# A change to a kernel

A Trainium2 kernel in raw Bass. Each change is traced through the code before it is run; then its result is given, and at the end why.

## The inputs

From the reference program:

~~~python
kernel_name = 'mk_gnn_ffn_d1_gnn_r32_cb6c92'
~~~

The reference program's inputs, by name, type and shape:

~~~text
x: float32 [3125, 256]
src: int32 [50000]
dst: int32 [50000]
edge_attr_64: float32 [50000, 64]
L0_gnn_W: float32 [256, 256]
L0_gnn_W_e: float32 [64, 256]
L0_gnn_att_src: float32 [8, 32]
L0_gnn_att_dst: float32 [8, 32]
L0_gnn_att_edge: float32 [8, 32]
L0_gnn_bias: float32 [256]
L0_gnn_gamma: float32 [256]
L0_gnn_beta: float32 [256]
L0_ffn_Wg: float32 [256, 8]
L0_ffn_bg: float32 [8]
L0_ffn_W1: float32 [8, 256, 1024]
L0_ffn_b1: float32 [8, 1024]
L0_ffn_W2: float32 [8, 1024, 256]
L0_ffn_b2: float32 [8, 256]
~~~

## The kernel

This version passes the check below. Parts that the changes do not touch are left out, as marked.

~~~python
import concourse.bass as bass
from concourse import mybir
from contextlib import ExitStack
F32 = mybir.dt.float32
BF16 = mybir.dt.bfloat16
I32 = mybir.dt.int32
U32 = mybir.dt.uint32
ALU = mybir.AluOpType
ACT = mybir.ActivationFunctionType
AX = mybir.AxisListType
ENG = mybir.EngineType
P = 128
BIG = 1.0e30
DMA = 16
class Step:
    def __init__(self, j, off):
        self.j, self.off, self.slot = j, off, off % 2
    def times(self, k, plus=0):
        return k * self.off + plus if self.j is None else self.j * (2 * k) + (k * self.off + plus)
    def uses(self, k):
        n = self.off // 2 + 1
        return k * n if self.j is None else self.j * k + k * n
    def next(self):
        return Step(self.j, self.off + 1)
class Counts:
# ... lines 26 to 30 left out
    def start(self, engine, which):
        for name in self.names[which]:
            engine.sem_inc(self.sems[name], 1)
    def wait(self, engine, name, value):
        engine.wait_ge(self.sems[name], value + 1)
def load_row(nc, engine, row, highest):
    return nc.values_load_multi_w_load_instructions(row, engines=[engine], min_val=0, max_val=highest)[1]
def two_step_loop(engine, steps, body):
    with engine.Fori(0, steps // 2) as j:
        body(Step(j, 0))
        body(Step(j, 1))
    if steps % 2:
        body(Step(None, steps - 1))
def build(nc, x, edges, edge_attr, W, W_e, att_src, att_dst, att_edge, g_bias, g_gamma, g_beta,
          Wg, bg, W1, b1, W2, b2, out):
    N, D = x.shape
    E, EDIM = edge_attr.shape
    HEADS, C = att_src.shape
    NX, _, HID = W1.shape
    KD = D // P
    KH = HID // P
    NT = -(-N // P)
    LAST = N - (NT - 1) * P
    CW = C + 1
    TW = HEADS * CW
# ... lines 56 to 62 stand in the diff
    SLOPE = 0.2
    assert GH == P and N > (NT - 1) * P and XS % 2 == 0
    table = nc.dram_tensor("node_table", (N, TW), F32).ap()
    slots_in = nc.dram_tensor("slots_in", ((XS + 2) * P, D), F32).ap()
    slots_out = nc.dram_tensor("slots_out", (XS * P, D), F32).ap()
    top = ExitStack()
# ... lines 69 to 74 left out
    with top:
        X = sb("X", [P, NT, D])
# ... lines 77 to 80 left out
        before = sb("before", [P, P])
# ... lines 82 to 84 left out
        iota_p = sb("iota_p", [P, 1])
# ... lines 86 to 88 left out
        eps = sb("eps", [P, 1])
# ... lines 90 to 98 left out
        with graph:
# ... lines 100 to 109 left out
            with prep:
# ... lines 111 to 128 left out
                first = ps("first", [P, GT])
# ... lines 130 to 157 left out
                with nc.Block() as block:
                    @block.sync
                    def _(sp):
                        sp.dma_start(dsti[:, :], edges[1, :].rearrange("(p f) -> p f", f=400)).then_inc(dst_in, DMA)
                        sp.wait_ge(consts, 1)
                        sp.dma_start(X[:, 0:NT - 1, :], x[0:(NT - 1) * P, :].rearrange("(t p) d -> p t d", p=P)
                                     ).then_inc(x_in, DMA)
                        sp.dma_start(X[0:LAST, NT - 1, :], x[(NT - 1) * P:N, :]).then_inc(x_in, DMA)
# ... lines 166 to 169 left out
                        for i in range(P // EDIM):
                            sp.dma_start(We[i * EDIM:(i + 1) * EDIM, :], W_e).then_inc(w_in, DMA)
# ... lines 172 to 174 left out
                        for t in range(NT):
                            rows = P if t < NT - 1 else LAST
                            sp.wait_ge(xp_copied, t + 1)
                            sp.dma_start(table[t * P:t * P + rows, :], TB[0:rows, t % 2, :]
                                         ).then_inc(table_out[t % 2], DMA)
                        for i in range(2):
                            sp.wait_ge(table_out[i], len(range(i, NT, 2)) * DMA)
                        sp.wait_ge(zero_set, 1)
# ... lines 183 to 188 left out
                        sp.wait_ge(zeros_out, -(-(XS + 2) // 8) * DMA)
# ... lines 190 to 213 left out
                    def _(dve):
# ... lines 215 to 224 left out
                        dve.sem_inc(counts_done, 1)
# ... lines 226 to 234 left out
                        for k in range(KD):
                            for i in range(2):
# ... lines 237 to 240 left out
                                link(nc.vector.tensor_reduce(dst, fold[:, i, k, :].rearrange("p (h c) -> p h c", c=C),
                                                             axis=AX.X, op=ALU.add))
                        link(nc.vector.tensor_tensor(fold[:, 2, 0, :], We[:, :], attb[:, 2, :], ALU.mult))
                        link(nc.vector.memset(We8[:, :, :], 0.0))
                        for i in range(P // EDIM):
                            half = slice(i * EDIM, (i + 1) * EDIM)
                            link(nc.vector.tensor_reduce(We8[half, i, :], fold[half, 2, 0, :].rearrange("p (h c) -> p h c", c=C),
                                                         axis=AX.X, op=ALU.add))
                        dve.sem_inc(folded, 1)
                        dve.wait_ge(std_done, 1)
                        link(nc.vector.reciprocal(rstd[:, :], rstd[:, :]))
                        for t in range(NT):
                            nc.vector.tensor_scalar(XN[:, t, :], X[:, t, :], mv[:, t, 0:1], rstd[:, t:t + 1],
                                                    ALU.subtract, ALU.mult).then_inc(xn_done, 1)
# ... lines 255 to 260 left out
                        dve.sem_inc(tiles_in, 1)
# ... lines 262 to 275 left out
                        dve.sem_inc(masks_done, 1)
# ... lines 277 to 300 left out
                    def _(act):
                        act.wait_ge(consts, 3)
                        act.wait_ge(var_done, 1)
                        nc.scalar.activation(rstd[:, :], mv[:, :, 1], ACT.Sqrt, bias=eps[:, :]).then_inc(std_done, 1)
                        for t in range(NT):
# ... lines 306 to 314 left out
                            nc.scalar.copy(TB[:, t % 2, :], pY[t % 2][:, 0:TW]).then_inc(xp_copied, 1)
# ... lines 316 to 345 left out
            with edge:
                es = lambda name, shape, dt=F32: sb(name, shape, dt, edge)
                two = range(2)
                SDi = [es(f"SDi{i}", [2 * G, P], I32) for i in two]
                SDf = es("SDf", [P, P])
                AT = es("AT", [P, G, EDIM])
                ATT = es("ATT", [P, G // 2, P])
                srcI = [es(f"srcI{i}", [P, G], I32) for i in two]
                dloc = es("dloc", [P, G])
                dst8 = es("dst8", [P, G, HEADS])
                OH = es("OH", [P, G, P])
                OHb = [es(f"OHb{i}", [P, G, P], BF16) for i in two]
                OHT = [es(f"OHT{i}", [P, G, P], BF16) for i in two]
                gath = [es(f"gath{i}", [P, G, TW]) for i in two]
# ... lines 360 to 367 left out
                endp = es("endp", [P, 4, G, HEADS], BF16)
# ... lines 369 to 371 left out
                penR = [es(f"penR{i}", [P, HEADS, G]) for i in two]
                mF = es("mF", [P, HEADS, G + 1])
                mR = es("mR", [P, HEADS, G])
                F = es("F", [P, HEADS, G + 1])
                R = es("R", [P, HEADS, G])
                M = es("M", [P, HEADS, G])
                Mp = es("Mp", [P, 3, HEADS, G], BF16)
                Mrest = es("Mrest", [P, HEADS, G])
# ... lines 380 to 385 stand in the diff
                pC = [pb(f"pC{i}", [P, 512], F32, edge) for i in two]
                es_ = lambda name: sem(name, edge)
                sd_landed = [es_(f"sd_landed{i}") for i in two]
                attr_landed = es_("attr_landed")
                g_landed = [es_(f"g_landed{i}") for i in two]
                S = Counts(es_,
                           sp="fetch_begun",
                           pool="gather_begun",
                           dve="init sd_taken src_ready dloc_ready dst_ready oh_ready dt_copied steps_done end_ready "
                               "pen_ready logit_sum alpha_ready scanned runend_ready end0_ready endr_ready end1_ready "
                               "ends_ready absent_ready mt_ready mr_ready f_done r_done max_ready mp0_ready mpr_ready "
                               "mp1_ready mp_ready diff_ready carry_ready sarg0_ready sarg_ready arg_ready weighted "
                               "acc_done rescaled",
                           act="turned_copied pens_ready oh_wide sc_ready ea_ready",
# ... lines 400 to 405 stand in the diff
                        def fetch(q, first):
                            rows = load_row(nc, ENG.SP, edge_row[0:1, bass.ds(q.times(G), G)], E - P)
                            if not first:
# ... lines 409 to 434 stand in the diff
                    def _(dve):
                        v = nc.vector
                        def when(name, value):
                            S.wait(dve, name, value)
                        S.start(dve, "dve")
                        v.memset(SDf[:, :], 0.0)
                        for i in two:
# ... lines 442 to 449 left out
                        def ids_to_float(q):
                            dve.wait_ge(sd_landed[q.slot], q.uses(G * DMA))
                            when("sd_turned", q.times(1))
                            v.tensor_copy(SDf[0:2 * G, :], SDi[q.slot][:, :]).then_inc(S["sd_taken"], 1)
                        def ids_by_edge(q):
                            when("sd_turned", q.times(1, 1))
                            ids = pA[q.slot][:, 0:2 * G].rearrange("p (t two) -> p t two", two=2)
                            v.tensor_copy(srcI[q.slot][:, :], ids[:, :, 0]).then_inc(S["src_ready"], 1)
                            v.tensor_tensor(dloc[:, :], ids[:, :, 1], geo[:, bass.ds(q.times(G), G)], ALU.subtract
# ... lines 459 to 591 stand in the diff
                            if not first:
# ... lines 593 to 629 stand in the diff
                        def when(name, value):
                            S.wait(pe, name, value)
                        def turn_ids(q):
                            when("sd_taken", q.times(1, 1))
                            nc.tensor.transpose(pA[q.slot][:, 0:P], SDf[:, :], ident[:, :]
                                                ).then_inc(S["sd_turned"], 1)
                        def fill(q, f, first):
                            if not (first and f < 2):
# ... lines 638 to 648 left out
                            last.then_inc(S["turned"], 1)
                        def turn_attr(q, first):
                            pe.wait_ge(attr_landed, q.times(G * DMA, G * DMA))
                            for f in range(2):
                                fill(q, f, first)
                        def turn_one_hot(q, first):
                            when("oh_ready", q.times(1, 1))
                            for f in range(2, FILLS):
                                fill(q, f, first)
                        def logits(q):
                            offs = load_row(nc, ENG.PE, ad_off[0:1, bass.ds(q.times(G), G)], (NT - 1) * HEADS)
                            when("dst_ready", q.times(1, 1))
                            when("turned_copied", q.times(FILLS, FILLS))
                            for t in range(0, G, 2):
                                nc.tensor.matmul(pA[q.slot][:, P + t * HEADS:P + (t + 2) * HEADS], ATT[:, t // 2, :],
                                                 We8[:, :, :].rearrange("p a h -> p (a h)"),
                                                 start=(t == 0), stop=False)
                            for t in range(G):
                                for i in range(3):
                                    last = nc.tensor.matmul(pA[q.slot][:, P + t * HEADS:P + (t + 1) * HEADS],
                                                            OHT[q.slot][:, t, :],
                                                            AD3[:, i, bass.ds(offs[t], HEADS)],
                                                            start=False, stop=(t == G - 1 and i == 2))
                            last.then_inc(S["logits_done"], 1)
# ... lines 673 to 691 stand in the diff
                                                 start=(t == 0), stop=False)
                                nc.tensor.matmul(m_out[:, 0, t, :], OHb[q.slot][:, t, :], endp[:, 1, t, :],
                                                 start=False, stop=False)
# ... lines 695 to 702 stand in the diff
                                                            OHT[q.slot][:, t, :], Mp[:, i, :, t],
# ... lines 704 to 724 stand in the diff
            ls = lambda name, shape, dt=F32: sb(name, shape, dt, late)
            b1_b = ls("b1_b", [P, NX * HID])
            b2_b = ls("b2_b", [P, NX * D])
            pos_i = ls("pos_i", [P, 2, NT], I32)
            w_top = ls("w_top", [P, 2, NT])
# ... lines 730 to 734 left out
            with route:
# ... lines 736 to 785 left out
                with nc.Block() as block:
                    @block.sync
                    def _(sp):
                        for b, a in ((bias_b, g_bias), (gamma_b, g_gamma), (beta_b, g_beta)):
                            sp.dma_start(b[:, :], a.partition_broadcast(P)).then_inc(affine_in, DMA)
                        sp.dma_start(Wg_s[:, :, :], Wg.rearrange("(k p) e -> p k e", p=P)).then_inc(gate_in, DMA)
                        sp.dma_start(bg_b[:, :], bg.partition_broadcast(P)).then_inc(gate_in, DMA)
# ... lines 793 to 797 left out
                    def _(pool):
# ... lines 799 to 806 left out
                        for t in range(NT):
                            for k in range(2):
                                nc.gpsimd.indirect_dma_start(
                                    out=slots_in[:, :],
                                    out_offset=bass.IndirectOffsetOnAxis(ap=pos_i[:, k, t:t + 1], axis=0),
# ... lines 812 to 815 left out
                    def _(dve):
# ... lines 817 to 823 left out
                        def norm_stats(done):
# ... lines 825 to 829 left out
                            last.then_inc(done, 1)
# ... lines 831 to 866 left out
                        for t in range(NT):
                            v.tensor_scalar(XN[:, t, :], Y[:, t, :], mv[:, t, 0:1], rstd[:, t:t + 1],
                                            ALU.subtract, ALU.mult).then_inc(z_done, 1)
# ... lines 870 to 902 left out
                        dve.sem_inc(sel_done, 1)
# ... lines 904 to 936 left out
                        dve.sem_inc(pos_done, 1)
# ... lines 938 to 961 left out
                    def _(act):
                        act.wait_ge(var1, 1)
                        nc.scalar.activation(rstd[:, :], mv[:, :, 1], ACT.Sqrt, bias=eps[:, :]).then_inc(std1, 1)
                        act.wait_ge(var2, 1)
                        nc.scalar.activation(rstd[:, :], mv[:, :, 1], ACT.Sqrt, bias=eps[:, :]).then_inc(std2, 1)
# ... lines 967 to 1000 left out
            with ffn:
                fs = lambda name, shape, dt=F32: sb(name, shape, dt, ffn)
                two = range(2)
# ... lines 1004 to 1020 left out
                with nc.Block() as block:
                    @block.sync
                    def _(sp):
                        def fetch(i, first):
                            row = sp.snap(i.times(P))
                            if not first:
                                T.wait(sp, "z_turned", i.times(1, -1))
                            sp.dma_start(Z[i.slot][:, :], slots_in[bass.ds(row, P), :]
                                         ).then_inc(z_landed[i.slot], DMA)
# ... lines 1030 to 1033 left out
                    def _(pool):
                        T.start(pool, "pool")
                        for e in range(2, NX):
                            done = pool.value_load(t_end[0:1, e - 2:e - 1], min_val=0, max_val=XS)
# ... lines 1038 to 1057 left out
                        def step(i):
                            if i.slot == 0:
                                nc.scalar.activation(warm[:, :], iota_p[:, :], ACT.Gelu)
                            T.wait(act, "h_turned", i.times(1, 1))
                            for k in two:
                                last = nc.scalar.copy(HT[i.slot][:, 4 * k:4 * k + 4, :],
                                                      pTh[k][:, :].rearrange("p (a b) -> p a b", b=P))
                            last.then_inc(T["h_copied"], 1)
                            gelu(i.next(), False)
                            store(i)
# ... lines 1068 to 1091 left out
                        def step(i):
                            off = dve.value_load(biases_flat[0:1, bass.ds(i.times(4, 1), 1)],
                                                 min_val=0, max_val=(NX - 1) * D)
                            bias(i.next(), False)
                            z_copy(i.next().next())
                            T.wait(dve, "down_done", i.times(1, 1))
                            dve.wait_ge(y_out[i.slot], i.uses(DMA))
                            v.tensor_tensor(Yo[i.slot][:, :], pY2[:, 0:D], b2_b[:, bass.ds(off, D)], ALU.add
                                            ).then_inc(T["y_ready"], 1)
# ... lines 1101 to 1212 left out
~~~

## The check

Each version is built for the chip and then run in the instruction-level simulator with its race detector on. The run must end, and the outputs must be finite and agree with the reference within bounds. A version can fail by a data race, a semaphore race, a deadlock, NaN or inf, wrong values, a read of memory that it has not written, or a refusal by the build. The simulator fills memory that was never written with NaN and refuses most reads of bytes that still belong to an earlier tile. The race detector takes semaphore waits and drains, with what follows from them, as order. Queue order serves between TensorE's matmuls and transposes, except in the row-tile case below; on another engine it does not order a compute instruction's write after an earlier compute instruction's read, whatever the distance. It also counts as data races, when nothing orders them, two engines on one PSUM bank and 32-partition quadrant, reads included; two matmuls from different row tiles of one tiling mode into one bank and quadrant; and two Pool instructions in which different Q7 cores both read or both write the same 16 partitions, the cores being counted from each operand's start partition. A wait on an engine's compute instruction covers its earlier compute instructions. Most reads of SBUF or PSUM bytes last written under another tensor's name are refused, padding included.

## Change 1, to the kernel above

~~~diff
--- before.py
+++ after.py
@@ -56,7 +56,7 @@
     G = 16
     GROUPS = -(-((E - 1) // P + 1 + NT) // G)
     TILES = GROUPS * G
-    GT = TILES + G
+    GT = TILES + 3 * G
     GH = G * HEADS
     XS = (2 * N + NX * (P - 1)) // P
     EPS = 1e-5
@@ -380,6 +380,7 @@
                 sarg = es("sarg", [P, HEADS])
                 sc = es("sc", [P, HEADS])
                 arg = es("arg", [P, G, HEADS])
+                warm_exp = es("warm_exp", [P, 1])
                 pA = [pb(f"pA{i}", [P, 512], F32, edge) for i in two]
                 pB = pb("pB", [P, 512], F32, edge)
                 pT = [pb(f"pT{i}", [P, 1024], BF16, edge) for i in two]
@@ -400,6 +401,7 @@
                            pe="sd_turned turned logits_done dt_turned alpha_turned ends_turned segmax_done "
                               "shift_done agg_done")
                 FILLS = 2 + 2
+                q0, q1, q2 = Step(None, 0), Step(None, 1), Step(None, 2)
                 with nc.Block() as block:
                     @block.sync
                     def _(sp):
@@ -409,26 +411,37 @@
                                 S.wait(sp, "turned", q.times(FILLS, 2 - FILLS))
                                 sp.sem_inc(S["fetch_begun"], 1)
                             for t in range(G):
-                                e0 = rows[t]
-                                sp.dma_start(SDi[q.slot][2 * t:2 * t + 2, :], edges[:, bass.ds(e0, P)]
+                                sp.dma_start(SDi[q.slot][2 * t:2 * t + 2, :], edges[:, bass.ds(rows[t], P)]
                                              ).then_inc(sd_landed[q.slot], DMA)
-                                sp.dma_start(AT[:, t, :], edge_attr[bass.ds(e0, P), :]
+                            for t in range(G):
+                                sp.dma_start(AT[:, t, :], edge_attr[bass.ds(rows[t], P), :]
                                              ).then_inc(attr_landed, DMA)
                         S.start(sp, "sp")
-                        fetch(Step(None, 0), True)
-                        two_step_loop(sp, GROUPS, lambda q: fetch(q.next(), False))
+                        fetch(q0, True)
+                        fetch(q1, False)
+                        fetch(q2, False)
+                        two_step_loop(sp, GROUPS, lambda q: fetch(q.next().next().next(), False))
                     @block.gpsimd
                     def _(pool):
-                        def gather(q):
+                        def gather(q, t):
+                            nc.gpsimd.indirect_dma_start(
+                                out=gath[q.slot][:, t, :], out_offset=None, in_=table[:, :],
+                                in_offset=bass.IndirectOffsetOnAxis(ap=srcI[q.slot][:, t:t + 1], axis=0),
+                            ).then_inc(g_landed[q.slot], DMA)
+                        def step(q):
+                            nx2 = q.next().next()
+                            S.wait(pool, "src_ready", nx2.times(1, 1))
+                            for t in range(0, G, 2):
+                                S.wait(pool, "agg_done", q.times(G, t + 2))
+                                pool.sem_inc(S["gather_begun"], 1)
+                                gather(nx2, t)
+                                gather(nx2, t + 1)
+                        S.start(pool, "pool")
+                        for q in (q0, q1):
                             S.wait(pool, "src_ready", q.times(1, 1))
-                            pool.sem_inc(S["gather_begun"], 1)
                             for t in range(G):
-                                nc.gpsimd.indirect_dma_start(
-                                    out=gath[q.slot][:, t, :], out_offset=None, in_=table[:, :],
-                                    in_offset=bass.IndirectOffsetOnAxis(ap=srcI[q.slot][:, t:t + 1], axis=0),
-                                ).then_inc(g_landed[q.slot], DMA)
-                        S.start(pool, "pool")
-                        two_step_loop(pool, GROUPS, gather)
+                                gather(q, t)
+                        two_step_loop(pool, GROUPS, step)
                     def flat(a):
                         return a.rearrange("p a b -> p (a b)")
                     @block.vector
@@ -459,133 +472,211 @@
                                             ).then_inc(S["dloc_ready"], 1)
                             v.tensor_copy(dst8[:, :, :], ids[:, :, 1].unsqueeze(2).broadcast_to([P, G, HEADS])
                                           ).then_inc(S["dst_ready"], 1)
-                        def one_hot(q):
+                        def one_hot(q, first=False):
                             when("dloc_ready", q.times(1, 1))
+                            if not first:
+                                when("oh_wide", q.times(4, -4))
                             v.tensor_tensor(OHb[q.slot][:, :, :],
                                             iota_row[:, :].unsqueeze(1).broadcast_to([P, G, P]),
                                             dloc[:, :].unsqueeze(2).broadcast_to([P, G, P]), ALU.is_equal
                                             ).then_inc(S["oh_ready"], 1)
-                        def segments(q):
+                        def segments_turned(q):
                             when("dt_turned", q.times(1, 1))
                             v.tensor_copy(dT[:, :], pA[q.slot][:, P + GH:P + GH + P]
                                           ).then_inc(S["dt_copied"], 1)
+                        def segments_step(q):
                             when("dt_copied", q.times(1, 1))
                             v.tensor_tensor(step_[:, 1:P], dT[:, 1:P], dT[:, 0:P - 1], ALU.subtract
                                             ).then_inc(S["steps_done"], 1)
+                        def segments_marks(q):
                             when("steps_done", q.times(1, 1))
                             v.tensor_scalar(seg_end[q.slot][:, 0:P - 1], step_[:, 1:P], 0.0, None, ALU.not_equal
                                             ).then_inc(S["end_ready"], 1)
                             v.tensor_scalar(seg_pen[q.slot][:, 1:P], step_[:, 1:P], 0.0, -BIG, ALU.not_equal,
                                             ALU.mult).then_inc(S["pen_ready"], 1)
-                        def step(q):
-                            nx = q.next()
-                            done = q.times(1, 1)
+                        def logits_sum(q):
                             dve.wait_ge(g_landed[q.slot], q.uses(G * DMA))
-                            when("logits_done", done)
-                            g4 = gath[q.slot][:, :, :].rearrange("p t (h c) -> p t h c", c=CW)
+                            when("logits_done", q.times(1, 1))
                             v.tensor_tensor(al0[:, :, :], pA[q.slot][:, P:P + GH].rearrange(
-                                "p (t h) -> p t h", h=HEADS), g4[:, :, :, C], ALU.add).then_inc(S["logit_sum"], 1)
-                            ids_to_float(nx)
-                            when("logit_sum", done)
+                                "p (t h) -> p t h", h=HEADS), gath4[q.slot][:, :, :, C], ALU.add
+                                            ).then_inc(S["logit_sum"], 1)
+                        def leaky(q):
+                            when("logit_sum", q.times(1, 1))
                             v.scalar_tensor_tensor(al[:, :, :], al0[:, :, :], SLOPE, al0[:, :, :], ALU.mult, ALU.max
                                                    ).then_inc(S["alpha_ready"], 1)
-                            ids_by_edge(nx)
-                            when("alpha_turned", done)
-                            when("pen_ready", done)
+                        def scan_runs(q):
+                            when("alpha_turned", q.times(1, 1))
+                            when("pen_ready", q.times(1, 1))
                             v.tensor_tensor_scan(run[:, :], seg_pen[q.slot][:, :], pB[:, 0:P], -BIG, ALU.add, ALU.max
                                                  ).then_inc(S["scanned"], 1)
-                            when("scanned", done)
+                        def keep_ends(q):
+                            when("scanned", q.times(1, 1))
                             v.tensor_tensor(runend[:, :], run[:, :], seg_end[q.slot][:, :], ALU.mult
                                             ).then_inc(S["runend_ready"], 1)
-                            one_hot(nx)
-                            when("ends_turned", done)
-                            part = [endp[:, i, :, :].rearrange("p t h -> p (t h)") for i in range(4)]
+                        part = [endp[:, i, :, :].rearrange("p t h -> p (t h)") for i in range(4)]
+                        def end_part0(q):
+                            when("ends_turned", q.times(1, 1))
                             v.tensor_copy(part[0], pB[:, P:2 * P]).then_inc(S["end0_ready"], 1)
                             v.tensor_copy(part[3], pB[:, 2 * P:3 * P])
-                            when("end0_ready", done)
+                        def end_rest(q):
+                            when("end0_ready", q.times(1, 1))
                             v.tensor_tensor(rest[:, :], pB[:, P:2 * P], part[0], ALU.subtract
                                             ).then_inc(S["endr_ready"], 1)
-                            when("endr_ready", done)
+                        def end_part1(q):
+                            when("endr_ready", q.times(1, 1))
                             v.tensor_copy(part[1], rest[:, :]).then_inc(S["end1_ready"], 1)
-                            when("end1_ready", done)
+                        def end_part2(q):
+                            when("end1_ready", q.times(1, 1))
                             v.tensor_tensor(part[2], rest[:, :], part[1], ALU.subtract
                                             ).then_inc(S["ends_ready"], 1)
-                            when("segmax_done", done)
+                        def tile_absent(q):
+                            when("segmax_done", q.times(1, 1))
                             v.tensor_scalar(absent[:, :, :], pB[:, GH:2 * GH].rearrange("p (t h) -> p t h", h=HEADS),
                                             BIG, -BIG, ALU.mult, ALU.add).then_inc(S["absent_ready"], 1)
-                            when("absent_ready", done)
+                        def tile_max(q):
+                            when("absent_ready", q.times(1, 1))
                             when("carry_ready", q.times(1))
                             v.tensor_tensor(mF[:, :, 1:G + 1], pB[:, 0:GH].rearrange("p (t h) -> p h t", h=HEADS),
                                             absent[:, :, :].rearrange("p t h -> p h t"), ALU.add
                                             ).then_inc(S["mt_ready"], 1)
-                            when("mt_ready", done)
-                            when("pens_ready", done)
+                        def scan_forward(q):
+                            when("mt_ready", q.times(1, 1))
+                            when("pens_ready", q.times(1, 1))
                             v.tensor_copy(mR[:, :, :], mF[:, :, 1:G + 1]).then_inc(S["mr_ready"], 1)
                             v.tensor_tensor_scan(flat(F[:, :, :]), flat(penF[q.slot][:, :, :]), flat(mF[:, :, :]),
                                                  -BIG, ALU.add, ALU.max).then_inc(S["f_done"], 1)
-                            when("mr_ready", done)
+                        def scan_back(q):
+                            when("mr_ready", q.times(1, 1))
                             v.tensor_tensor_scan(flat(R[:, :, :])[:, ::-1], flat(penR[q.slot][:, :, :])[:, ::-1],
                                                  flat(mR[:, :, :])[:, ::-1], -BIG, ALU.add, ALU.max
                                                  ).then_inc(S["r_done"], 1)
-                            when("r_done", done)
-                            when("f_done", done)
+                        def bin_max(q):
+                            when("r_done", q.times(1, 1))
+                            when("f_done", q.times(1, 1))
                             v.tensor_tensor(M[:, :, :], F[:, :, 1:G + 1], R[:, :, :], ALU.max
                                             ).then_inc(S["max_ready"], 1)
-                            when("max_ready", done)
+                        def max_part0(q):
+                            when("max_ready", q.times(1, 1))
                             v.tensor_copy(Mp[:, 0, :, :], M[:, :, :]).then_inc(S["mp0_ready"], 1)
                             v.tensor_tensor(sarg[:, :], mF[:, :, 0], M[:, :, 0], ALU.subtract
                                             ).then_inc(S["sarg0_ready"], 1)
-                            when("mp0_ready", done)
+                        def max_rest(q):
+                            when("mp0_ready", q.times(1, 1))
                             v.tensor_tensor(Mrest[:, :, :], M[:, :, :], Mp[:, 0, :, :], ALU.subtract
                                             ).then_inc(S["mpr_ready"], 1)
-                            when("sarg0_ready", done)
+                            when("sarg0_ready", q.times(1, 1))
                             v.tensor_copy(mF[:, :, 0], M[:, :, G - 1]).then_inc(S["carry_ready"], 1)
-                            when("mpr_ready", done)
+                        def max_part1(q):
+                            when("mpr_ready", q.times(1, 1))
                             v.tensor_copy(Mp[:, 1, :, :], Mrest[:, :, :]).then_inc(S["mp1_ready"], 1)
-                            when("mp1_ready", done)
+                        def max_part2(q):
+                            when("mp1_ready", q.times(1, 1))
                             v.tensor_tensor(Mp[:, 2, :, :], Mrest[:, :, :], Mp[:, 1, :, :], ALU.subtract
                                             ).then_inc(S["mp_ready"], 1)
                             when("sc_ready", q.times(1))
                             v.tensor_scalar(sarg[:, :], sarg[:, :], penb[:, bass.ds(q.times(G), 1)], None, ALU.add
                                             ).then_inc(S["sarg_ready"], 1)
-                            when("shift_done", done)
+                        def exponents(q):
+                            when("shift_done", q.times(1, 1))
                             v.tensor_tensor(arg[:, :, :], al[:, :, :],
                                             pB[:, 3 * P:3 * P + GH].rearrange("p (t h) -> p t h", h=HEADS),
                                             ALU.subtract).then_inc(S["diff_ready"], 1)
-                            when("diff_ready", done)
+                        def keep_low(q):
+                            when("diff_ready", q.times(1, 1))
                             v.tensor_scalar_min(arg[:, :, :], arg[:, :, :], 0.0).then_inc(S["arg_ready"], 1)
+                        def step(q):
+                            nx = q.next()
+                            nx2 = nx.next()
+                            nx3 = nx2.next()
+                            g4 = gath4[q.slot]
                             offs = load_row(nc, ENG.DVE, acc_off[0:1, bass.ds(q.times(G), G)], (NT - 1) * TW)
-                            when("sc_ready", done)
-                            when("acc_done", q.times(G))
                             head = acc[:, bass.ds(offs[0], TW)].rearrange("p (h c) -> p h c", c=CW)
-                            v.tensor_tensor(head, head, sc[:, :].unsqueeze(2).broadcast_to([P, HEADS, CW]), ALU.mult
-                                            ).then_inc(S["rescaled"], 1)
-                            when("ea_ready", done)
                             def weigh(t):
-                                v.tensor_tensor(g4[:, t, :, 0:C], g4[:, t, :, 0:C],
-                                                g4[:, t, :, C].unsqueeze(2).broadcast_to([P, HEADS, C]), ALU.mult
-                                                ).then_inc(S["weighted"], 1)
-                            weigh(0)
-                            weigh(1)
-                            for t in range(G):
-                                if t + 2 < G:
-                                    weigh(t + 2)
+                                v.tensor_tensor(g4[:, t:t + 2, :, 0:C], g4[:, t:t + 2, :, 0:C],
+                                                g4[:, t:t + 2, :, C].unsqueeze(3).broadcast_to([P, 2, HEADS, C]),
+                                                ALU.mult).then_inc(S["weighted"], 1)
+                            def add(t):
                                 when("agg_done", q.times(G, t + 1))
                                 when("acc_done", q.times(G, t))
                                 if t == 0:
-                                    when("rescaled", done)
+                                    when("rescaled", q.times(1, 1))
                                 a = acc[:, bass.ds(offs[t], TW)]
                                 v.tensor_tensor(a, a, pC[t % 2][:, 0:TW], ALU.add).then_inc(S["acc_done"], 1)
-                            segments(nx)
-                        q0 = Step(None, 0)
+                            when("ea_ready", q.times(1, 1))
+                            weigh(0)
+                            when("sc_ready", q.times(1, 1))
+                            when("acc_done", q.times(G))
+                            v.tensor_tensor(head, head, sc[:, :].unsqueeze(2).broadcast_to([P, HEADS, CW]), ALU.mult
+                                            ).then_inc(S["rescaled"], 1)
+                            weigh(2)
+                            add(0)
+                            add(1)
+                            weigh(4)
+                            add(2)
+                            logits_sum(nx)
+                            add(3)
+                            leaky(nx)
+                            weigh(6)
+                            scan_runs(nx)
+                            add(4)
+                            keep_ends(nx)
+                            one_hot(nx2)
+                            end_part0(nx)
+                            add(5)
+                            end_rest(nx)
+                            weigh(8)
+                            end_part1(nx)
+                            add(6)
+                            end_part2(nx)
+                            add(7)
+                            weigh(10)
+                            tile_absent(nx)
+                            add(8)
+                            tile_max(nx)
+                            ids_to_float(nx3)
+                            scan_forward(nx)
+                            add(9)
+                            scan_back(nx)
+                            weigh(12)
+                            bin_max(nx)
+                            add(10)
+                            max_part0(nx)
+                            segments_turned(nx2)
+                            max_rest(nx)
+                            segments_step(nx2)
+                            max_part1(nx)
+                            weigh(14)
+                            max_part2(nx)
+                            segments_marks(nx2)
+                            add(11)
+                            add(12)
+                            exponents(nx)
+                            add(13)
+                            keep_low(nx)
+                            ids_by_edge(nx3)
+                            add(14)
+                            add(15)
+                        gath4 = [g[:, :, :].rearrange("p t (h c) -> p t h c", c=CW) for g in gath]
                         ids_to_float(q0)
                         ids_by_edge(q0)
-                        one_hot(q0)
-                        segments(q0)
+                        one_hot(q0, first=True)
+                        for stage in (segments_turned, segments_step, segments_marks):
+                            stage(q0)
+                        ids_to_float(q1)
+                        ids_by_edge(q1)
+                        for stage in (logits_sum, leaky, scan_runs, keep_ends, end_part0, end_rest, end_part1,
+                                      end_part2, tile_absent, tile_max, scan_forward, scan_back, bin_max,
+                                      max_part0, max_rest, max_part1, max_part2, exponents, keep_low):
+                            stage(q0)
+                        one_hot(q1, first=True)
+                        for stage in (segments_turned, segments_step, segments_marks):
+                            stage(q1)
+                        ids_to_float(q2)
+                        ids_by_edge(q2)
                         two_step_loop(dve, GROUPS, step)
                     @block.scalar
                     def _(act):
-                        def prepare(q, first):
+                        def penalties(q, first):
                             S.wait(act, "init", 1)
                             p16 = penb[:, bass.ds(q.times(G), G)].unsqueeze(1).broadcast_to([P, HEADS, G])
                             p15 = penb[:, bass.ds(q.times(G, 1), G - 1)].unsqueeze(1).broadcast_to([P, HEADS, G - 1])
@@ -593,37 +684,61 @@
                                 S.wait(act, "max_ready", q.times(1, -1))
                             nc.scalar.copy(penF[q.slot][:, :, 1:G + 1], p16)
                             nc.scalar.copy(penR[q.slot][:, :, 0:G - 1], p15).then_inc(S["pens_ready"], 1)
+                        def attributes(q):
+                            S.wait(act, "logits_done", q.times(1))
+                            for f in range(2):
+                                S.wait(act, "turned", q.times(FILLS, f + 1))
+                                nc.scalar.copy(ATT[:, 4 * f:4 * f + 4, :],
+                                               pT[f % 2][:, :].bitcast(F32).rearrange("p (a b) -> p a b", b=P)
+                                               ).then_inc(S["turned_copied"], 1)
+                        def one_hots_turned(q, first):
                             if not first:
                                 S.wait(act, "shift_done", q.times(1, -1))
-                                S.wait(act, "logits_done", q.times(1))
-                            for f in range(FILLS):
+                            for f in range(2, FILLS):
                                 S.wait(act, "turned", q.times(FILLS, f + 1))
-                                if f < 2:
-                                    nc.scalar.copy(ATT[:, 4 * f:4 * f + 4, :],
-                                                   pT[f % 2][:, :].bitcast(F32).rearrange("p (a b) -> p a b", b=P)
-                                                   ).then_inc(S["turned_copied"], 1)
-                                else:
-                                    nc.scalar.copy(OHT[q.slot][:, 8 * (f - 2):8 * (f - 2) + 8, :],
-                                                   pT[f % 2][:, :].rearrange("p (a b) -> p a b", b=P)
-                                                   ).then_inc(S["turned_copied"], 1)
-                        def widen(q):
+                                nc.scalar.copy(OHT[q.slot][:, 8 * (f - 2):8 * (f - 2) + 8, :],
+                                               pT[f % 2][:, :].rearrange("p (a b) -> p a b", b=P)
+                                               ).then_inc(S["turned_copied"], 1)
+                        def widen(q, k):
                             S.wait(act, "oh_ready", q.times(1, 1))
-                            S.wait(act, "agg_done", q.times(G))
-                            for k in range(4):
-                                nc.scalar.copy(OH[:, 4 * k:4 * k + 4, :], OHb[q.slot][:, 4 * k:4 * k + 4, :]
-                                               ).then_inc(S["oh_wide"], 1)
-                        def step(q):
-                            widen(q)
-                            prepare(q.next(), False)
-                            done = q.times(1, 1)
-                            S.wait(act, "sarg_ready", done)
+                            S.wait(act, "agg_done", q.times(G, 4 * k + 4 - G))
+                            nc.scalar.copy(OH[:, 4 * k:4 * k + 4, :], OHb[q.slot][:, 4 * k:4 * k + 4, :]
+                                           ).then_inc(S["oh_wide"], 1)
+                        def shrink(q):
+                            S.wait(act, "sarg_ready", q.times(1, 1))
                             S.wait(act, "rescaled", q.times(1))
                             nc.scalar.activation(sc[:, :], sarg[:, :], ACT.Exp).then_inc(S["sc_ready"], 1)
-                            S.wait(act, "arg_ready", done)
+                        def weights(q):
+                            S.wait(act, "arg_ready", q.times(1, 1))
                             g4 = gath[q.slot][:, :, :].rearrange("p t (h c) -> p t h c", c=CW)
                             nc.scalar.activation(g4[:, :, :, C], arg[:, :, :], ACT.Exp).then_inc(S["ea_ready"], 1)
+                        def step(q):
+                            nx = q.next()
+                            nx2 = nx.next()
+                            if q.slot == 0:
+                                nc.scalar.activation(warm_exp[:, :], iota_p[:, :], ACT.Exp)
+                            attributes(nx2)
+                            widen(nx, 0)
+                            one_hots_turned(nx2, False)
+                            widen(nx, 1)
+                            penalties(nx2, False)
+                            shrink(nx)
+                            widen(nx, 2)
+                            weights(nx)
+                            widen(nx, 3)
                         S.start(act, "act")
-                        prepare(Step(None, 0), True)
+                        penalties(q0, True)
+                        attributes(q0)
+                        one_hots_turned(q0, True)
+                        shrink(q0)
+                        weights(q0)
+                        penalties(q1, True)
+                        attributes(q1)
+                        one_hots_turned(q1, True)
+                        S.wait(act, "oh_ready", 1)
+                        for k in range(4):
+                            nc.scalar.copy(OH[:, 4 * k:4 * k + 4, :], OHb[0][:, 4 * k:4 * k + 4, :]
+                                           ).then_inc(S["oh_wide"], 1)
                         two_step_loop(act, GROUPS, step)
                     @block.tensor
                     def _(pe):
@@ -673,19 +788,17 @@
                             nc.tensor.transpose(pA[q.slot][:, P + GH:P + GH + P],
                                                 dst8[:, :, :].rearrange("p t h -> p (t h)"), ident[:, :]
                                                 ).then_inc(S["dt_turned"], 1)
-                        def step(q):
-                            nx = q.next()
-                            done = q.times(1, 1)
-                            turn_ids(nx)
-                            when("alpha_ready", done)
+                        def turn_alpha(q):
+                            when("alpha_ready", q.times(1, 1))
                             nc.tensor.transpose(pB[:, 0:P], al[:, :, :].rearrange("p t h -> p (t h)"), ident[:, :]
                                                 ).then_inc(S["alpha_turned"], 1)
-                            turn_attr(nx, False)
-                            when("runend_ready", done)
+                        def turn_ends(q):
+                            when("runend_ready", q.times(1, 1))
                             nc.tensor.transpose(pB[:, P:2 * P], runend[:, :], ident[:, :])
                             nc.tensor.transpose(pB[:, 2 * P:3 * P], seg_end[q.slot][:, :], ident[:, :]
                                                 ).then_inc(S["ends_turned"], 1)
-                            when("ends_ready", done)
+                        def node_max(q):
+                            when("ends_ready", q.times(1, 1))
                             m_out = pB[:, 0:2 * GH].rearrange("p (a t h) -> p a t h", a=2, h=HEADS)
                             for t in range(G):
                                 nc.tensor.matmul(m_out[:, :, t, :], OHb[q.slot][:, t, :], endp[:, 0:4:3, t, :],
@@ -695,8 +808,8 @@
                                 last = nc.tensor.matmul(m_out[:, 0, t, :], OHb[q.slot][:, t, :], endp[:, 2, t, :],
                                                         start=False, stop=(t == G - 1))
                             last.then_inc(S["segmax_done"], 1)
-                            turn_one_hot(nx, False)
-                            when("mp_ready", done)
+                        def edge_max(q):
+                            when("mp_ready", q.times(1, 1))
                             for t in range(G):
                                 for i in range(3):
                                     last = nc.tensor.matmul(pB[:, 3 * P + t * HEADS:3 * P + (t + 1) * HEADS],
@@ -704,21 +817,46 @@
                                                             start=(t == 0 and i == 0),
                                                             stop=(t == G - 1 and i == 2))
                             last.then_inc(S["shift_done"], 1)
-                            logits(nx)
-                            for t in range(G):
-                                when("weighted", q.times(G, t + 1))
-                                if t % 4 == 0:
+                        def step(q):
+                            nx = q.next()
+                            nx2 = nx.next()
+                            def sums(*tiles):
+                                for t in tiles:
+                                    when("weighted", q.times(G // 2, t // 2 + 1))
                                     when("oh_wide", q.times(4, t // 4 + 1))
-                                if t >= 2:
-                                    when("acc_done", q.times(G, t - 1))
-                                nc.tensor.matmul(pC[t % 2][:, 0:TW], OH[:, t, :], gath[q.slot][:, t, :],
-                                                 start=True, stop=True).then_inc(S["agg_done"], 1)
+                                    if t >= 2:
+                                        when("acc_done", q.times(G, t - 1))
+                                    nc.tensor.matmul(pC[t % 2][:, 0:TW], OH[:, t, :], gath[q.slot][:, t, :],
+                                                     start=True, stop=True).then_inc(S["agg_done"], 1)
+                            sums(0, 1)
+                            turn_attr(nx2, False)
+                            sums(2, 3)
+                            turn_alpha(nx)
+                            sums(4)
+                            turn_ends(nx)
+                            sums(5)
+                            turn_one_hot(nx2, False)
+                            sums(6)
+                            node_max(nx)
+                            sums(7, 8)
+                            logits(nx2)
+                            sums(9, 10)
+                            turn_ids(nx2.next())
+                            sums(11)
+                            edge_max(nx)
+                            sums(12, 13, 14, 15)
                         S.start(pe, "pe")
-                        q0 = Step(None, 0)
                         turn_ids(q0)
                         turn_attr(q0, True)
                         turn_one_hot(q0, True)
                         logits(q0)
+                        turn_ids(q1)
+                        for stage in (turn_alpha, turn_ends, node_max, edge_max):
+                            stage(q0)
+                        turn_attr(q1, False)
+                        turn_one_hot(q1, False)
+                        logits(q1)
+                        turn_ids(q2)
                         two_step_loop(pe, GROUPS, step)
         late = ExitStack()
         with late:
~~~

### Trace

1. Hunks, in order.
 - GT grows by 2G: `first` and the GT-wide tables.
 - `warm_exp` [P,1] is added.
 - `q0, q1, q2` are added.
 - SP fetches three groups ahead: SDi, AT, `sd_landed`, `attr_landed`.
 - Pool gathers two groups ahead into `gath[q.slot]`, gated by `agg_done`.
 - DVE stages are split and interleaved; `weigh` takes two tiles; `one_hot` waits `oh_wide`.
 - ACT is split into `penalties`, `attributes`, `one_hots_turned`, `widen`, `shrink`, `weights`.
 - PE interleaves `sums` with stages of nx, nx2 and nx3 on pA, pB, pC, pT.

2. Are the index rows long enough? The last loop q is GROUPS-1, so SP reads `edge_row` at group GROUPS+2, ending at (GROUPS+3)*G = TILES+3G = GT. `penb` and `geo` reach no further. A GT-wide fp32 row in one PSUM bank must stay within 512 columns; with E = 50000 and N = 3125 from the inputs, GROUPS is 26 and GT is 464. Growth is 128 bytes per fp32 GT row.

3. Does fetch overwrite live bytes? fetch(q2) waits `turned` 4*2-2 = 6, that is, after q1's attribute fills. AT is then free. SDi[0] was read by `ids_to_float(q0)`, whose `sd_taken` PE waited on before it turned anything. fetch(q3) waits 10, after q2's attributes. The in-loop sequence is the same, and reuse closes.

4. Does the gather overwrite gath too early? At q=0, t=0 the wait is `agg_done` 2, and the write is to tiles 0 and 1 of slot 0. PE waited `weighted` 1 before those matmuls, and `weigh(0)` covers both tiles after `ea_ready`. At q=1, t=14 the wait is 32. For srcI, `ids_by_edge(nx3)` writes srcI[nx.slot] after `logits_sum(nx)` waited for all of gather(nx) through `g_landed`. Closed.

5. Is `weigh` legal? Its operands are [P,2,HEADS,C], three free dims beside the partition. The Trainium skill's scalar-operand page gives tensor_tensor three 3-D patterns, and its SBUF page takes the partition from dim 0 separately. The written columns 0:C are disjoint from column C. Legal.

6. DVE buffers, write after read:
 - dT: `segments_marks` waits `steps_done` before the next copy.
 - step_: `scan_runs(nx)` waits `pen_ready` before `segments_step(nx2)`.
 - seg_end: `end_part0` waits `ends_turned`.
 - dloc and dst8: `ids_by_edge(nx3)` waits `sd_turned`, and PE issues `turn_ids(nx3)` after `turn_one_hot(nx2)` and `logits(nx2)`.
 - OHb: `one_hot(nx2)` waits `oh_wide` 4(q+1), which is widen(q) complete; `tile_absent(q)` covered node_max(q).
 - sarg: the step opens with `sc_ready` q+1.
 - arg: `ea_ready` opens the step; `keep_low` waits `diff_ready`.
 All close.

7. PSUM banks. pA[nx.slot]: `turn_ids(nx3)` waits `sd_taken`, issued after `logits_sum(nx)`. `logits(nx2)` waits `dst_ready`, the last read of ids in pA[q.slot]. pB: each PE write follows a DVE increment placed after that stage's reads (`alpha_ready`, `runend_ready`, `ends_ready`, `mp_ready`). pC: matmul t waits `acc_done` t-1, so add(t-2) is finished. No collision appears.

8. Is there a cycle? In a middle trip PE does sums(0,1), turn_attr(nx2), sums(2,3), turn_alpha(nx). DVE reaches add(3) after agg 4 and then `leaky`, as PE needs. sums(4) needs add(2), already issued. `turn_ends` needs keep_ends, behind add(4) and sums(4). `node_max` needs end_part2, behind add(6) and sums(6). `logits(nx2)` needs `one_hots_turned`, where ACT is held only by widen(nx,0) at agg 16q+4 and the `turned` counts. `edge_max` needs max_part2, issued before add(11). add(12) follows PE's sums(12), and exponents follows edge_max. In the prologue ACT reaches `weights(q0)` after DVE's `keep_low(q0)`, then serves q1's fills; PE's turn_attr(q1) needs only q0's copies. No cycle, given that the left-out `fill` wait is the usual two-buffer count.

9. ACT: widen(nx,k) waits agg 16q+4k+4, so OH's quarter is free. `one_hots_turned(nx2)` waits shift_done q+1, so OHT[q.slot] is free. `penalties(nx2)` waits max_ready q+1. `warm_exp` reads iota_p, a tensor from the top stack, and its result is unused.

10. What is still outstanding at the end? Last trip q = GROUPS-1. Pool issues gather(nx2) for group GROUPS+1, sixteen indirect DMAs. DVE's last `g_landed` wait is `logits_sum(nx)`, group GROUPS. No printed line waits for group GROUPS+1. Before the change Pool gathered exactly GROUPS groups, each one waited on.

11. Similarly SP's last fetch is group GROUPS+2. Its ids are awaited by `ids_to_float(nx3)`, but PE's last `turn_attr(nx2)` is group GROUPS+1. The sixteen AT loads of GROUPS+2 are never awaited. Before, fetch ended at GROUPS and `turn_attr(nx)` waited for it.

12. Does this matter? All engine blocks end directly at `two_step_loop`; then the edge and graph stacks close, and `with late:` allocates `b1_b`, `b2_b` and the route and ffn tensors. The last two gathers are issued only after the final `agg_done`, with only add(15) left on DVE, so they can still be in flight when DVE reaches the block's end. The Trainium skill's DMA page says the full completion semaphore is what shows that data has landed; the queue or issuing engine does not. An engine barrier therefore supplies no order for SP's attribute loads.

13. Could the later tensors avoid those bytes? gath is two [P, G, TW] fp32 buffers and AT is another edge tensor; after graph closes, the large late, route and ffn tensors are allocated from that freed space. Exact addresses are left out, so overlap is probable rather than proven. `attr_landed` also leaves scope with increments pending, so a semaphore complaint is the second possibility. How the block's exit treats outstanding DMAs is not printed.

14. Forecast: the steady pipeline closes in waits, banks and order. The weak place is the tail: the attribute half of fetch(GROUPS+2) is never awaited, and later tensors may be written over bytes those DMAs still target. A data race ranks first among faults, ahead of a semaphore race. It depends on placement and the block's exit, so a pass remains quite possible.

Verdict before the run: it fails with a data race (chance of passing: 45 in 100).

### Result

The version produced NaN or inf.

~~~text
NonfiniteError: dt.float32@iota_p_set:[[1, 128], [1, 1]]_acted has 39 nonfinite elements, 30.46875%
~~~

## Trying a fix

The message names `iota_p` as the operand of a ScalarE instruction with a [128, 1] result, of which 39 elements are nonfinite. Change 1 added `nc.scalar.activation(warm_exp[:, :], iota_p[:, :], ACT.Exp)`. By its name and the count, `iota_p` very likely holds the partition number, 0 to 127; the line that fills it is left out. The largest fp32 value is about 3.4e38, so exp stays finite to 88 and overflows from 89 on. Partitions 89 to 127 are exactly 39 of 128, or 30.46875 percent. So nothing unwritten was read: the unused result is inf. The repair here gives Exp a small finite input. `eps` is [P, 1], comes from the same top stack, and ScalarE already reads it as a bias before and after this block. The other printed warm call, `ACT.Gelu` on `iota_p`, stays finite up to 127 and needs no change.

~~~diff
--- before.py
+++ after.py
@@ -717,5 +717,5 @@
                             nx2 = nx.next()
                             if q.slot == 0:
-                                nc.scalar.activation(warm_exp[:, :], iota_p[:, :], ACT.Exp)
+                                nc.scalar.activation(warm_exp[:, :], eps[:, :], ACT.Exp)
                             attributes(nx2)
                             widen(nx, 0)
~~~

With a tiny constant as input every element of `warm_exp` is about 1, so the inf goes. The line keeps its place, adds no wait and needs no space, and `eps` is only read. The main risk is a fault that the early stop hid: the attribute loads of GROUPS+2 are never awaited before the later stacks reuse space. The steady loop appears ordered, so a pass is somewhat more likely than not. Chance of passing: 62 in 100.

The patched version failed with a data race.

~~~text
RaceCondition: Single-core race (core 0)
WRITE(b1_b) without proper synchronization with prior op WRITE(AT) that updates attr_landed to 7184, but this WRITE only waited on attr_landed >= 7168. Both are SDMA packets (numbered per (queue, engine) ring, over the whole run, in the order their producers registered them): prior is packets on HWDGE queue of SP (qSPDynamicHW) engines 0,1,2,3,4,5,6,7,8,9,10,11,12,13,14,15 (#955 on engine 0); current is packets on HWDGE queue of SP (qSPDynamicHW) engines 0,1,2,3,4,5,6,7,8,9,10,11,12,13,14,15 (#976 on engine 0): same ring (engine 0), but no packet from #955 up to (not including) #976 carries DM [cut]
[cut]
~~~

### A second try, on top of the first

The first try's fault is gone: the inf no longer stops the run, and a second fault shows that it hid, the one of steps 10 to 12. The prior WRITE(AT) raises `attr_landed` to 7184, while the WRITE(b1_b) has behind it only a wait for 7168. One group adds 16 * 16 = 256, so 7168 is 28 groups, GROUPS + 2, the last that `turn_attr(nx2)` awaits; 7184 is the first load of group GROUPS + 2. Change 1 moved fetch to `q.next().next().next()` without a wait for those sixteen loads. Gather(GROUPS + 1) likewise has no wait on `g_landed`; the ids are awaited by `ids_to_float(nx3)`. Each issuing engine must await its full count before the block ends. Fewer fetches would break the index stages run ahead. The message is cut after "carries DM".

~~~diff
--- before.py
+++ after.py
@@ -422,4 +422,5 @@
                         fetch(q2, False)
                         two_step_loop(sp, GROUPS, lambda q: fetch(q.next().next().next(), False))
+                        sp.wait_ge(attr_landed, (GROUPS + 3) * G * DMA)
                     @block.gpsimd
                     def _(pool):
@@ -443,4 +444,6 @@
                                 gather(q, t)
                         two_step_loop(pool, GROUPS, step)
+                        last_gather = Step(None, GROUPS + 1)
+                        pool.wait_ge(g_landed[last_gather.slot], last_gather.uses(G * DMA))
                     def flat(a):
                         return a.rearrange("p a b -> p (a b)")
~~~

SP now waits for all GROUPS + 3 groups, 29 * 256 = 7424, and Pool for every gather of the last slot, before the block ends; DVE already awaits group GROUPS in the other slot. Both counts equal what is issued, so neither wait can hang unless the loop itself does. The remaining risk is a further race in the later stages, or a value fault, that this stop hid. The steady loop has run through without complaint, which favours a pass. Chance of passing: 85 in 100.

The patched version passed the check.

The run confirms both patches together; it was not run on a chip. The waits cure the tail, though nothing uses the loads and gathers that they add a wait for. No run tested Pool's wait alone. "Each issuing engine must await its full count" is too strong: a wait on another engine before the block ends would also do, and the unused last attribute loads and gathers could be skipped while the ids are still fetched. That the block's exit orders later work after these waits rests on lines not printed.

## Why change 1 failed

The first rule comes from the check and the message: no ScalarE activation may produce inf, even in a result that nobody reads. The Trainium skill's ScalarE page says that exp overflows far positive. No printed line reads `warm_exp`, so on a chip the inf would stay in scratch: only the checker objects. The passing kernel has `ACT.Gelu` on the same `iota_p`, and what protected it is the function.

The second fault is one that a chip could meet. A DMA's write is ordered before a later write to the same bytes by a wait for its full count. The race report settles what step 13 left open: `b1_b` is laid over bytes of AT. Both DMAs are issued from SP, yet within one ring a later packet's write is not ordered after an earlier one's. Before the change fetch ended at group GROUPS, whose attributes `turn_attr(nx)` awaited, and each gather was awaited by DVE.

The trace in hindsight. Step 9 went wrong. It wrote "`warm_exp` reads iota_p, a tensor from the top stack, and its result is unused" and closed there. It checked who owns the bytes and who reads the result, but not the value, and did not ask whether an unread result can fail a check on NaN and inf. The printed name `iota_p`, `P = 128` and `ACT.Exp` pointed to it.

Step 12 has a false detail: when the last two gathers are released, `add(15)` need not be all that is left on DVE. The matmul of tile 15 waits only for the add of tile 13, so `keep_low(nx)`, `ids_by_edge(nx3)` and `add(14)` may still be ahead as well. None of these awaits the gathers of group GROUPS+1. Steps 10 and 11 counted rightly, and the first try's run bore the tail argument out for the attribute loads: with the inf gone, the data race that step 14 ranked first appeared. The forecast missed only the event that comes earlier and stops the run before the tail. The gathers' half was not reported by any run; the patched version awaits both halves. Step 13 was right to call overlap probable rather than proven from the printed lines.

To carry over. When a change adds a throwaway activation to warm a table, evaluate the function on the real range of its input: under this check an activation's unread overflow still fails, and an input safe for Gelu need not be safe for Exp. When a change fetches further ahead, also count what the last trips issue and who awaits it before the space is reused.
